# A change to a kernel

A Trainium2 kernel in raw Bass. Each change is traced through the code before it is run; then its result is given, and at the end why.

## The inputs

From the reference program:

~~~python
kernel_name = 'mk_dlrm_tower_d1_rec_r8_937e51'
~~~

The reference program's inputs, by name, type and shape:

~~~text
r_dense_features: float32 [512, 128]
ids: int32 [512, 26]
tbl_0: float32 [1250, 128]
tbl_1: float32 [1000, 128]
tbl_2: float32 [1250, 128]
tbl_3: float32 [125000, 128]
tbl_4: float32 [12500, 128]
tbl_5: float32 [1250, 128]
tbl_6: float32 [1000, 128]
tbl_7: float32 [1000, 128]
tbl_8: float32 [12500, 128]
tbl_9: float32 [12500, 128]
tbl_10: float32 [1000, 128]
tbl_11: float32 [1250, 128]
tbl_12: float32 [12500, 128]
tbl_13: float32 [1000, 128]
tbl_14: float32 [12500, 128]
tbl_15: float32 [1000, 128]
tbl_16: float32 [1000, 128]
tbl_17: float32 [1250, 128]
tbl_18: float32 [12500, 128]
tbl_19: float32 [12500, 128]
tbl_20: float32 [1250, 128]
tbl_21: float32 [1000, 128]
tbl_22: float32 [1000, 128]
tbl_23: float32 [12500, 128]
tbl_24: float32 [1000, 128]
tbl_25: float32 [1000, 128]
W_top1: float32 [607, 512]
b_top1: float32 [512]
W_top2: float32 [512, 256]
b_top2: float32 [256]
W_top3: float32 [256, 1]
~~~

## The kernel

This version passes the check below.

~~~python
from contextlib import ExitStack
import numpy as np
import concourse.bass as bass
from concourse import mybir
ALU = mybir.AluOpType
ACT = mybir.ActivationFunctionType
F32 = mybir.dt.float32
F32R = mybir.dt.float32r
I32 = mybir.dt.int32
U32 = mybir.dt.uint32
P = 128
BATCH, DIM, TABLES = 512, 128, 26
TILES = BATCH // P
FEATURES = TABLES + 1
H1, H2 = 512, 256
ROWS = [1250, 1000, 1250, 125000, 12500, 1250, 1000, 1000, 12500, 12500, 1000, 1250, 12500,
        1000, 12500, 1000, 1000, 1250, 12500, 12500, 1250, 1000, 1000, 12500, 1000, 1000]
ONEHOT = [1, 6, 7, 10, 13, 15, 16, 21, 22, 24, 25]
GATHERED = [t for t in range(TABLES) if t not in ONEHOT]
NOH, NG = len(ONEHOT), len(GATHERED)
CHUNKS = 8
PADDED_ROWS = P * CHUNKS
PARTS = 2
SLOT_FEATURE = [0] + [1 + t for t in ONEHOT] + [1 + t for t in GATHERED]
SLOTS = 32
REACH = FEATURES // 2
VECTORS = REACH + 1
QUADS = P // 4
UNITS = [(0, 8, 0), (8, 8, 1), (16, 8, 0), (24, 8, 1)]
REGION_BANKS = [2, 2]
BLOCKS = 4
CLASSES = -(-VECTORS // BLOCKS)
SCALAR_MOVES = (2, 3)
GROUP = 4
GROUPS = [list(range(g, min(g + GROUP, NG))) for g in range(0, NG, GROUP)]
RING = 4
GROUP_BEHIND = {1: 1, 3: 1, 4: 1, 6: 1, 7: 1, 9: 1, 10: 1}
LANDED_BEFORE_NEXT = (0, 1, 2, 3)
WARM_UP = 24
HALVES = 2
SPREAD_REGION = {"vector": 0, "scalar": 1}
SCALAR_CHUNKS = 1
FILL = 30
def class_vectors(k):
    return min(BLOCKS, VECTORS - BLOCKS * k)
def block_partitions(r):
    return 32 * sum(class_vectors(k) > r for k in range(CLASSES))
def plan_steps():
    groups = [("group", t, g) for t in range(TILES) for g in range(len(GROUPS))]
    def take(t, n):
        out = [x for x in groups[:n] if x[1] <= t]
        del groups[:len(out)]
        return out
    def front(i):
        return [("cast", i, 0)] if i < NOH else []
    def rest(i):
        return [("bcast", i), ("mark", i, 0), ("cast", i, 1), ("mark", i, 1)] if i < NOH else []
    steps = front(0) + rest(0) + front(1) + rest(1)
    for i in range(NOH):
        steps += front(i + 2) + [("onehot", i)] + rest(i + 2)
        if i == 0:
            steps.append(("dense",))
        steps += take(TILES, GROUP_BEHIND.get(i, 0))
    def grams(t):
        return take(t, len(GROUPS)) + [("gram", t, u) for u in range(len(UNITS))]
    def layers(t):
        return [("layer1", t, 0), ("layer1", t, 1), ("layer2", t)]
    steps += grams(0) + grams(1) + layers(0) + layers(1)
    steps += grams(2) + layers(2) + grams(3) + layers(3)
    return steps + [("turn",)]
STEPS = plan_steps()
def plan_ring():
    number, emptied_by = {}, {}
    for s in STEPS:
        if s[0] not in ("bcast", "cast", "mark", "gram"):
            number[s] = len(number)
            emptied_by[s] = "scalar"
            if s[0] == "layer2" or (s[0] == "layer1" and s[2] == 1) or (s[0] == "group" and s[1] > 1 and s[2] % 2):
                emptied_by[s] = "vector"
    return number, emptied_by
USE, EMPTIED_BY = plan_ring()
USES = sorted(USE, key=USE.get)
def emptied(engine, last_use):
    return sum(EMPTIED_BY[s] == engine for s in USES[:last_use + 1])
def build(nc, dense, ids_cols, ids_rows, tables, w_pairs, w_dense_a, w_dense_b, b1, w2, b2, w3, out):
    ctx = ExitStack()
    with ctx:
        def sb(name, shape, dt=F32):
            return ctx.enter_context(nc.sbuf_tensor(name, shape, dt))
        def sem(name):
            return ctx.enter_context(nc.semaphore(name))
        idx = sb("idx", [P, TILES * TABLES], I32)
        ids_in = sb("ids_in", [NOH, BATCH], I32)
        ids_r = sb("ids_r", [NOH, BATCH], F32R)
        pick = sb("pick", [NOH, NOH], F32R)
        row = sb("row", [P, CHUNKS])
        minus_row = sb("minus_row", [P, CHUNKS])
        ident = sb("ident", [P, P])
        dense_sb = sb("dense_sb", [P, TILES, DIM])
        gath = sb("gath", [P, 2, NG, DIM])
        xT = sb("xT", [P, TILES, QUADS, 4, SLOTS])
        table = sb("table", [P, 3, CHUNKS * DIM])
        parts = sb("parts", [P, 2, PARTS, CHUNKS * DIM], F32R)
        distance = sb("distance", [P, 2, BATCH])
        onehot = sb("onehot", [P, 2, CHUNKS, BATCH], F32R)
        overlaid = sb("overlaid", [P, REACH], I32)
        stage = sb("stage", [P, 2, 4, VECTORS, QUADS])
        pairs = sb("pairs", [P, 2, BLOCKS, P])
        wp = sb("wp", [P, BLOCKS, H1])
        wd = sb("wd", [P, 3, H1])
        denseT = sb("denseT", [P, BATCH])
        b1_sb = sb("b1_sb", [P, H1 // P])
        w2_sb = sb("w2_sb", [P, H1 // P, H2])
        b2_bc = sb("b2_bc", [P, H2])
        w3_bc = sb("w3_bc", [P, H2])
        h1T = sb("h1T", [P, 2, H1 // P, P])
        h2 = sb("h2", [P, H2])
        h2w = sb("h2w", [P, H2])
        y = sb("y", [P, TILES])
        y_rows = sb("y_rows", [TILES, P])
        bank = [ctx.enter_context(nc.psum_tensor(f"bank{i}", [P, 512], F32)) for i in range(RING)]
        gram = [ctx.enter_context(nc.psum_tensor(f"gram{i}", [P, 4 * banks, P], F32))
                for i, banks in enumerate(REGION_BANKS)]
        idx_loaded = sem("idx_loaded")
        ids_loaded = sem("ids_loaded")
        ids_rounded = sem("ids_rounded")
        pick_ready = sem("pick_ready")
        bcast_full = sem("bcast_full")
        table_loaded = [sem(f"table_loaded{i}") for i in range(NOH)]
        dense_loaded = sem("dense_loaded")
        wd_loaded = sem("wd_loaded")
        wp_loaded = sem("wp_loaded")
        b1_loaded = sem("b1_loaded")
        w2_loaded = sem("w2_loaded")
        b2_loaded = sem("b2_loaded")
        w3_loaded = sem("w3_loaded")
        rows_in = [[sem(f"rows_in{p}_{g}") for g in range(len(GROUPS))] for p in range(2)]
        ident_zeroed = sem("ident_zeroed")
        ident_ready = sem("ident_ready")
        row_ready = sem("row_ready")
        minus_row_ready = sem("minus_row_ready")
        pads_zeroed = sem("pads_zeroed")
        wd_summed = sem("wd_summed")
        distance_ready = sem("distance_ready")
        onehots_ready = {"scalar": sem("onehots_by_scalar"), "vector": sem("onehots_by_vector")}
        high_ready = sem("high_ready")
        parts_ready = sem("parts_ready")
        half_used = sem("half_used")
        bank_full = sem("bank_full")
        freed = {"scalar": sem("freed_by_scalar"), "vector": sem("freed_by_vector")}
        gram_full = sem("gram_full")
        base_copied = sem("base_copied")
        mask_filled = sem("mask_filled")
        mask_ready = sem("mask_ready")
        staged = sem("staged")
        moved = {"scalar": sem("moved_by_scalar"), "vector": sem("moved_by_vector")}
        denseT_copied = sem("denseT_copied")
        h2_biased = sem("h2_biased")
        y_ready = sem("y_ready")
        y_turned = sem("y_turned")
        y_stored = sem("y_stored")
        block = ctx.enter_context(nc.Block())
        @block.sync
        def _(sp):
            sp.dma_start(idx[:], ids_cols).then_inc(idx_loaded, 16)
            def load_table(i):
                if i >= 3:
                    sp.wait_ge(parts_ready, HALVES * (i - 2))
                sp.dma_start(table[:, i % 3, :], tables[ONEHOT[i]].rearrange("(p c) d -> p (c d)", c=CHUNKS)
                             ).then_inc(table_loaded[i], 16)
            load_table(0)
            load_table(1)
            sp.dma_start(dense_sb[:], dense).then_inc(dense_loaded, 16)
            load_table(2)
            sp.dma_start(wd[:, 0, :], w_dense_a).then_inc(wd_loaded, 16)
            sp.dma_start(wd[:, 1, :], w_dense_b).then_inc(wd_loaded, 16)
            for i in range(3, NOH):
                load_table(i)
            full = sum(block_partitions(r) == P for r in range(BLOCKS))
            last = block_partitions(BLOCKS - 1)
            sp.dma_start(wp[:, 0:full, :], w_pairs[:, 0:full, :]).then_inc(wp_loaded, 16)
            sp.dma_start(wp[0:last, full:BLOCKS, :], w_pairs[0:last, full:BLOCKS, :]).then_inc(wp_loaded, 16)
            sp.dma_start(b1_sb[:], b1).then_inc(b1_loaded, 16)
            sp.dma_start(w2_sb[:], w2).then_inc(w2_loaded, 16)
            sp.dma_start(b2_bc[:], b2.broadcast_to([P, H2])).then_inc(b2_loaded, 16)
            sp.dma_start(w3_bc[:], w3.broadcast_to([P, H2])).then_inc(w3_loaded, 16)
            sp.wait_ge(y_turned, 1)
            sp.dma_start(out.rearrange("(t p) o -> t (p o)", t=TILES), y_rows[:]).then_inc(y_stored, 16)
            sp.wait_ge(y_stored, 16)
        @block.gpsimd
        def _(pool):
            nc.gpsimd.memset(ident[:], 0.0).then_inc(ident_zeroed, 1)
            pool.wait_ge(ident_zeroed, 1)
            nc.gpsimd.affine_select(out=ident[:], in_=ident[:], compare_op=ALU.not_equal, fill=1.0, base=0,
                                    pattern=[[-1, P]], channel_multiplier=1).then_inc(ident_ready, 1)
            nc.gpsimd.iota(row[:], [[1, CHUNKS]], base=0, channel_multiplier=CHUNKS,
                           allow_small_or_imprecise_dtypes=True).then_inc(row_ready, 1)
            nc.gpsimd.iota(minus_row[:], [[-1, CHUNKS]], base=0, channel_multiplier=-CHUNKS,
                           allow_small_or_imprecise_dtypes=True).then_inc(minus_row_ready, 1)
            mask = overlaid[0:32, :]
            nc.gpsimd.memset(mask, 1).then_inc(mask_filled, 1)
            pool.wait_ge(mask_filled, 1)
            nc.gpsimd.affine_select(out=mask, in_=mask, compare_op=ALU.is_gt, fill=0.0, base=0,
                                    pattern=[[-1, REACH]], channel_multiplier=1).then_inc(mask_filled, 1)
            pool.wait_ge(mask_filled, 2)
            nc.gpsimd.affine_select(out=mask, in_=mask, compare_op=ALU.is_ge, fill=0.0, base=REACH,
                                    pattern=[[1, REACH]], channel_multiplier=-1).then_inc(mask_filled, 1)
            pool.wait_ge(idx_loaded, 16)
            for t in range(TILES):
                for g, group in enumerate(GROUPS):
                    if t >= 2:
                        pool.wait_ge(bank_full, USE[("group", t - 2, g)] + 1)
                    for s in group:
                        nc.gpsimd.indirect_dma_start(
                            gath[:, t % 2, s, :], None, tables[GATHERED[s]],
                            bass.IndirectOffsetOnAxis(
                                idx[:, t * TABLES + GATHERED[s]:t * TABLES + GATHERED[s] + 1].bitcast(U32), 0),
                        ).then_inc(rows_in[t % 2][g], 16)
                    if g in LANDED_BEFORE_NEXT:
                        pool.wait_ge(rows_in[t % 2][g], 16 * len(group) * (t // 2 + 1))
        def unit_columns(s, first, n):
            _, t, u = s
            first_quad, quads, region = UNITS[u]
            return (stage[:, t % 2, :, 0:n, first_quad:first_quad + quads],
                    gram[region][:, 0:quads, 0:4 * FEATURES].rearrange("p q (j c) -> p j c q", j=4)[:, :, first:first + n, :])
        def bcast_bank(i, engine):
            n = BATCH // P
            return gram[SPREAD_REGION[engine]][:, i % 2 * n:i % 2 * n + n, :].rearrange("p a b -> p (a b)")
        def half_chunks(half):
            n = CHUNKS // HALVES
            chunks = list(range(half * n, half * n + n))
            return chunks[:n - SCALAR_CHUNKS], chunks[n - SCALAR_CHUNKS:]
        def half_columns(half):
            n = CHUNKS * DIM // HALVES
            return slice(half * n, half * n + n)
        def moves(t, classes):
            for k in classes:
                for j in range(4):
                    n = class_vectors(k)
                    yield (pairs[32 * k:32 * k + 32, t % 2, 0:n, QUADS * j:QUADS * j + QUADS],
                           stage[32 * j:32 * j + 32, t % 2, j, BLOCKS * k:BLOCKS * k + n, :])
        def feature_bank(s):
            src = bank[USE[s] % RING]
            if s[0] == "dense":
                return (xT[:, :, :, :, 0].rearrange("p t q j -> p t j q"),
                        src[:].rearrange("p (t j q) -> p t j q", t=TILES, j=4))
            if s[0] == "onehot":
                return (xT[:, :, :, :, 1 + s[1]].rearrange("p t q j -> p t j q"),
                        src[:].rearrange("p (t j q) -> p t j q", t=TILES, j=4))
            _, t, g = s
            s0, n = 1 + NOH + GROUPS[g][0], len(GROUPS[g])
            return (xT[:, t, :, :, s0:s0 + n].rearrange("p q j s -> p s j q"),
                    src[:, 0:n * P].rearrange("p (s j q) -> p s j q", s=n, j=4))
        def hidden(s):
            _, t, half = s
            for n in range(H1 // P // HALVES):
                c = half * (H1 // P // HALVES) + n
                yield h1T[:, t % 2, c, :], bank[USE[s] % RING][:, n * P:(n + 1) * P], b1_sb[:, c:c + 1]
        @block.scalar
        def _(act):
            act.dma_start(ids_in[:], ids_rows).then_inc(ids_loaded, 16)
            act.wait_ge(ident_ready, 1)
            nc.scalar.copy(pick[:], ident[0:NOH, 0:NOH]).then_inc(pick_ready, 1)
            act.wait_ge(ids_loaded, 16)
            nc.scalar.copy(ids_r[:], ids_in[:]).then_inc(ids_rounded, 1)
            act.wait_ge(minus_row_ready, 1)
            for s in STEPS:
                if s in USE and EMPTIED_BY[s] == "scalar":
                    act.wait_ge(bank_full, USE[s] + 1)
                if s[0] == "cast":
                    _, i, half = s
                    act.wait_ge(table_loaded[i], 16)
                    if i >= 2:
                        if half == 0:
                            act.wait_ge(half_used, i - 1)
                        else:
                            act.wait_ge(bank_full, USE[("onehot", i - 2)] + 1)
                    c = half_columns(half)
                    nc.scalar.copy(parts[:, i % 2, 0, c], table[:, i % 3, c]).then_inc(high_ready, 1)
                elif s[0] == "mark":
                    _, i, half = s
                    if half == 0:
                        act.wait_ge(bcast_full, i + 1)
                    for k, c in enumerate(half_chunks(half)[1]):
                        n = (HALVES * i + half) * SCALAR_CHUNKS + k
                        if n >= 2:
                            act.wait_ge(onehots_ready["scalar"], n - 1)
                        nc.scalar.activation(distance[:, n % 2, :], bcast_bank(i, "scalar"), ACT.Abs,
                                             bias=minus_row[:, c:c + 1]).then_inc(distance_ready, 1)
                        act.wait_ge(distance_ready, n + 1)
                        nc.scalar.activation(onehot[:, i % 2, c, :], distance[:, n % 2, :], ACT.Relu, bias=1.0,
                                             scale=-1.0).then_inc(onehots_ready["scalar"], 1)
                elif s[0] == "gram":
                    n = len(UNITS) * s[1] + s[2]
                    act.wait_ge(gram_full, n + 1)
                    t, u = s[1:]
                    if t >= 2 and u == 0:
                        act.wait_ge(moved["vector"], t - 1)
                    dst, src = unit_columns(s, REACH, VECTORS)
                    nc.scalar.copy(dst, src).then_inc(base_copied, 1)
                    if u == len(UNITS) - 1:
                        if t >= 2:
                            act.wait_ge(bank_full, USE[("layer1", t - 2, 1)] + 1)
                        act.wait_ge(staged, n + 1)
                        for dst, src in moves(t, SCALAR_MOVES):
                            last = nc.scalar.copy(dst, src)
                        last.then_inc(moved["scalar"], 1)
                elif s[0] == "layer1" and EMPTIED_BY[s] == "scalar":
                    if s == ("layer1", 0, 0):
                        act.wait_ge(b1_loaded, 16)
                    if s[1] >= 2:
                        act.wait_ge(bank_full, USE[("layer2", s[1] - 2)] + 1)
                    for dst, src, bias in hidden(s):
                        last = nc.scalar.activation(dst, src, ACT.Relu, bias=bias)
                    last.then_inc(freed["scalar"], 1)
                elif s[0] == "turn":
                    nc.scalar.copy(y_rows[:], bank[USE[s] % RING][0:TILES, 0:P]).then_inc(y_turned, 1)
                elif s in USE and EMPTIED_BY[s] == "scalar":
                    if s[0] == "dense":
                        nc.scalar.copy(denseT[:], bank[USE[s] % RING][:]).then_inc(denseT_copied, 1)
                    dst, src = feature_bank(s)
                    nc.scalar.copy(dst, src).then_inc(freed["scalar"], 1)
        @block.vector
        def _(dve):
            nc.vector.memset(xT[:, :, :, :, FEATURES:SLOTS], 0.0).then_inc(pads_zeroed, 1)
            dve.wait_ge(row_ready, 1)
            dve.wait_ge(mask_filled, 3)
            for j in range(1, 4):
                nc.vector.tensor_copy(overlaid[32 * j:32 * j + 32, :], overlaid[0:32, :]).then_inc(mask_ready, 1)
            for s in STEPS:
                if s in USE and EMPTIED_BY[s] == "vector":
                    dve.wait_ge(bank_full, USE[s] + 1)
                if s[0] == "cast":
                    _, i, half = s
                    dve.wait_ge(high_ready, HALVES * i + half + 1)
                    c = half_columns(half)
                    nc.vector.tensor_tensor(parts[:, i % 2, 1, c], table[:, i % 3, c],
                                            parts[:, i % 2, 0, c].bitcast(F32), ALU.subtract).then_inc(parts_ready, 1)
                elif s[0] == "mark":
                    _, i, half = s
                    if half == 0:
                        dve.wait_ge(bcast_full, i + 1)
                    for c in half_chunks(half)[0]:
                        last = nc.vector.tensor_scalar(onehot[:, i % 2, c, :], bcast_bank(i, "vector"),
                                                       row[:, c:c + 1], None, ALU.is_equal)
                    last.then_inc(onehots_ready["vector"], 1)
                elif s[0] == "gram":
                    n = len(UNITS) * s[1] + s[2]
                    if n == 0:
                        dve.wait_ge(mask_ready, 3)
                    t, u = s[1:]
                    dve.wait_ge(base_copied, n + 1)
                    dst, src = unit_columns(s, 0, REACH)
                    mask = overlaid[:].unsqueeze(1).unsqueeze(3).broadcast_to([P, 4, REACH, UNITS[u][1]])
                    nc.vector.copy_predicated(dst, mask, src).then_inc(staged, 1)
                    if u == len(UNITS) - 1:
                        if t >= 2:
                            dve.wait_ge(bank_full, USE[("layer1", t - 2, 1)] + 1)
                        dve.wait_ge(staged, n + 1)
                        for dst, src in moves(t, [k for k in range(CLASSES) if k not in SCALAR_MOVES]):
                            last = nc.vector.tensor_copy(dst, src)
                        last.then_inc(moved["vector"], 1)
                elif s[0] == "layer1" and EMPTIED_BY[s] == "vector":
                    if s == ("layer1", 0, 1):
                        dve.wait_ge(b1_loaded, 16)
                    if s[1] >= 2:
                        dve.wait_ge(bank_full, USE[("layer2", s[1] - 2)] + 1)
                    for dst, src, bias in hidden(s):
                        last = nc.vector.tensor_scalar(dst, src, bias, 0.0, ALU.add, ALU.max)
                    last.then_inc(freed["vector"], 1)
                elif s[0] == "layer2":
                    t = s[1]
                    if t == 0:
                        dve.wait_ge(b2_loaded, 16)
                        dve.wait_ge(w3_loaded, 16)
                    else:
                        dve.wait_ge(y_ready, t)
                    nc.vector.tensor_tensor(h2[:], bank[USE[s] % RING][:, 0:H2], b2_bc[:], ALU.add
                                            ).then_inc(freed["vector"], 1)
                    dve.wait_ge(freed["vector"], emptied("vector", USE[s]))
                    nc.vector.scalar_tensor_tensor(out=h2w[:], in0=h2[:], scalar=0.0, in1=w3_bc[:], op0=ALU.max,
                                                   op1=ALU.mult, accum_out=y[:, t:t + 1]).then_inc(y_ready, 1)
                elif s in USE and EMPTIED_BY[s] == "vector":
                    dst, src = feature_bank(s)
                    nc.vector.tensor_copy(dst, src).then_inc(freed["vector"], 1)
                if s == ("dense",):
                    dve.wait_ge(wd_loaded, 32)
                    nc.vector.tensor_tensor(wd[:, 2, :], wd[:, 0, :], wd[:, 1, :], ALU.add).then_inc(wd_summed, 1)
        @block.tensor
        def _(pe):
            def wait_emptied(last_use):
                for engine in freed:
                    if emptied(engine, last_use):
                        pe.wait_ge(freed[engine], emptied(engine, last_use))
            pe.wait_ge(ident_ready, 1)
            for _ in range(WARM_UP):
                nc.tensor.transpose(bank[0][:, 0:P], ident[:], ident[:])
            for s in STEPS:
                if s in USE:
                    dst = bank[USE[s] % RING]
                    if USE[s] >= RING:
                        wait_emptied(USE[s] - RING)
                if s[0] == "bcast":
                    i = s[1]
                    if i == 0:
                        pe.wait_ge(pick_ready, 1)
                        pe.wait_ge(ids_rounded, 1)
                    for engine in SPREAD_REGION:
                        last = nc.tensor.matmul(bcast_bank(i, engine), pick[:, i:i + 1].broadcast_to([NOH, P]),
                                                ids_r[:], start=True, stop=True)
                    last.then_inc(bcast_full, 1)
                if s[0] == "dense":
                    pe.wait_ge(dense_loaded, 16)
                    for t in range(TILES):
                        last = nc.tensor.transpose(dst[:, t * P:(t + 1) * P], dense_sb[:, t, :], ident[:])
                    last.then_inc(bank_full, 1)
                elif s[0] == "onehot":
                    i = s[1]
                    for c in range(CHUNKS):
                        if c % (CHUNKS // HALVES) == 0:
                            half = HALVES * i + c // (CHUNKS // HALVES)
                            pe.wait_ge(onehots_ready["scalar"], SCALAR_CHUNKS * (half + 1))
                            pe.wait_ge(onehots_ready["vector"], half + 1)
                            pe.wait_ge(parts_ready, half + 1)
                        for part in range(PARTS):
                            last = nc.tensor.matmul(dst[:], parts[:, i % 2, part, c * DIM:(c + 1) * DIM],
                                                    onehot[:, i % 2, c, :],
                                                    start=(c == 0 and part == 0),
                                                    stop=(c == CHUNKS - 1 and part == PARTS - 1))
                        if c == CHUNKS // HALVES - 1:
                            last.then_inc(half_used, 1)
                    last.then_inc(bank_full, 1)
                elif s[0] == "group":
                    _, t, g = s
                    pe.wait_ge(rows_in[t % 2][g], 16 * len(GROUPS[g]) * (t // 2 + 1))
                    for n, slot in enumerate(GROUPS[g]):
                        last = nc.tensor.transpose(dst[:, n * P:(n + 1) * P], gath[:, t % 2, slot, :], ident[:])
                    last.then_inc(bank_full, 1)
                elif s[0] == "gram":
                    _, t, u = s
                    n = len(UNITS) * t + u
                    if n == 0:
                        pe.wait_ge(pads_zeroed, 1)
                    if u == 0:
                        wait_emptied(max(USE[x] for x in USE if x[0] in ("dense", "onehot") or
                                         (x[0] == "group" and x[1] == t)))
                    first_quad, quads, region = UNITS[u]
                    earlier = [m for m in range(n) if UNITS[m % len(UNITS)][2] == region]
                    if earlier:
                        pe.wait_ge(staged, earlier[-1] + 1)
                    for q in range(quads):
                        quad = xT[:, t, first_quad + q, :, :]
                        last = nc.tensor.matmul(gram[region][:, q, 0:4 * FEATURES], quad, quad[:, :, 0:FEATURES],
                                                start=True, stop=True)
                    last.then_inc(gram_full, 1)
                elif s[0] == "layer1":
                    _, t, half = s
                    if t == 0:
                        pe.wait_ge(wd_summed, 1)
                        pe.wait_ge(denseT_copied, 1)
                        pe.wait_ge(wp_loaded, 32)
                    if (t, half) == (TILES - 1, 0):
                        for _ in range(FILL):
                            nc.tensor.transpose(dst[:, 0:P], ident[:], ident[:])
                    for engine in moved:
                        pe.wait_ge(moved[engine], t + 1)
                    for n in range(H1 // P // HALVES):
                        h = slice((half * (H1 // P // HALVES) + n) * P, (half * (H1 // P // HALVES) + n + 1) * P)
                        to = dst[:, n * P:(n + 1) * P]
                        nc.tensor.matmul(to, wd[:, 2, h], denseT[:, t * P:(t + 1) * P], start=True, stop=False)
                        for r in range(BLOCKS):
                            k = block_partitions(r)
                            last = nc.tensor.matmul(to, wp[0:k, r, h], pairs[0:k, t % 2, r, :],
                                                    start=False, stop=(r == BLOCKS - 1))
                    last.then_inc(bank_full, 1)
                elif s[0] == "layer2":
                    t = s[1]
                    if t == 0:
                        pe.wait_ge(w2_loaded, 16)
                    for c in range(H1 // P):
                        if c % (H1 // P // HALVES) == 0:
                            half = ("layer1", t, c // (H1 // P // HALVES))
                            pe.wait_ge(freed[EMPTIED_BY[half]], emptied(EMPTIED_BY[half], USE[half]))
                        last = nc.tensor.matmul(dst[:, 0:H2], h1T[:, t % 2, c, :], w2_sb[:, c, :],
                                                start=(c == 0), stop=(c == H1 // P - 1))
                    last.then_inc(bank_full, 1)
                elif s[0] == "turn":
                    pe.wait_ge(y_ready, TILES)
                    nc.tensor.matmul(dst[0:TILES, 0:P], y[:], ident[:], start=True, stop=True).then_inc(bank_full, 1)
def pair_rows():
    first = np.cumsum([0] + [FEATURES - 1 - f for f in range(FEATURES - 1)])
    rows = np.full((P, BLOCKS), -1)
    for m in range(VECTORS):
        for slot in range(FEATURES):
            column = m if m < slot <= m + REACH and m < REACH else m + REACH
            if (slot - column) % FEATURES in range(1, REACH + 1):
                lo, hi = sorted((SLOT_FEATURE[slot], SLOT_FEATURE[column]))
                rows[32 * (m // BLOCKS) + slot, m % BLOCKS] = DIM + first[lo] + hi - lo - 1
    assert sorted(rows[rows >= 0]) == list(range(DIM, DIM + FEATURES * REACH))
    return rows
def kernel(**inputs):
    import concourse.bacc as bacc
    from concourse.bass_utils import run_bass_kernel_spmd
    w1 = np.asarray(inputs["W_top1"])
    ids = np.asarray(inputs["ids"])
    rows = pair_rows()
    w_pairs = np.zeros((P, BLOCKS, H1), w1.dtype)
    w_pairs[rows >= 0] = w1[rows[rows >= 0]]
    arrays = {
        "dense": np.asarray(inputs["r_dense_features"]).reshape(TILES, P, DIM).transpose(1, 0, 2),
        "ids_cols": ids.reshape(TILES, P, TABLES).transpose(1, 0, 2).reshape(P, TILES * TABLES),
        "ids_rows": ids.T[ONEHOT],
        **{f"tbl_{t}": np.asarray(inputs[f"tbl_{t}"]) for t in GATHERED},
        **{f"tbl_{t}": np.pad(np.asarray(inputs[f"tbl_{t}"]), ((0, PADDED_ROWS - ROWS[t]), (0, 0))) for t in ONEHOT},
        "w_pairs": w_pairs,
        "w_dense_a": w1[:DIM],
        "w_dense_b": w1[-DIM:],
        "b1": np.asarray(inputs["b_top1"]).reshape(H1 // P, P).T,
        "w2": np.asarray(inputs["W_top2"]).reshape(H1 // P, P, H2).transpose(1, 0, 2),
        "b2": np.asarray(inputs["b_top2"]).reshape(1, H2),
        "w3": np.asarray(inputs["W_top3"]).reshape(1, H2),
    }
    arrays = {f"in_{k}": np.ascontiguousarray(v) for k, v in arrays.items()}
    nc = bacc.Bacc("TRN2", target_bir_lowering=False, num_devices=1)
    aps = {k[3:]: nc.dram_tensor(k, v.shape, mybir.dt.from_np(v.dtype), kind="ExternalInput").ap()
           for k, v in arrays.items()}
    out = nc.dram_tensor("out", (BATCH, 1), F32, kind="ExternalOutput").ap()
    build(nc, aps["dense"], aps["ids_cols"], aps["ids_rows"], [aps[f"tbl_{t}"] for t in range(TABLES)],
          aps["w_pairs"], aps["w_dense_a"], aps["w_dense_b"], aps["b1"], aps["w2"], aps["b2"], aps["w3"], out)
    return run_bass_kernel_spmd(nc, [arrays], core_ids=[0]).results[0]["out"]
~~~

## The check

Each version is built for the chip and then run in the instruction-level simulator with its race detector on. The run must end, and the outputs must be finite and agree with the reference within bounds. A version can fail by a data race, a semaphore race, a deadlock, NaN or inf, wrong values, a read of memory that it has not written, or a refusal by the build. The simulator fills memory that was never written with NaN and refuses most reads of bytes that still belong to an earlier tile. The race detector takes semaphore waits and drains, with what follows from them, as order. Queue order serves between TensorE's matmuls and transposes, except in the row-tile case below; on another engine it does not order a compute instruction's write after an earlier compute instruction's read, whatever the distance. It also counts as data races, when nothing orders them, two engines on one PSUM bank and 32-partition quadrant, reads included; two matmuls from different row tiles of one tiling mode into one bank and quadrant; and two Pool instructions in which different Q7 cores both read or both write the same 16 partitions, the cores being counted from each operand's start partition. A wait on an engine's compute instruction covers its earlier compute instructions. Most reads of SBUF or PSUM bytes last written under another tensor's name are refused, padding included.

## Change 1, to the kernel above

~~~diff
--- before.py
+++ after.py
@@ -15,7 +15,7 @@
 H1, H2 = 512, 256
 ROWS = [1250, 1000, 1250, 125000, 12500, 1250, 1000, 1000, 12500, 12500, 1000, 1250, 12500,
         1000, 12500, 1000, 1000, 1250, 12500, 12500, 1250, 1000, 1000, 12500, 1000, 1000]
-ONEHOT = [1, 6, 7, 10, 13, 15, 16, 21, 22, 24, 25]
+ONEHOT = [1, 6, 7, 10, 13, 15, 16, 21, 22, 24]
 GATHERED = [t for t in range(TABLES) if t not in ONEHOT]
 NOH, NG = len(ONEHOT), len(GATHERED)
 CHUNKS = 8
@@ -34,13 +34,14 @@
 GROUP = 4
 GROUPS = [list(range(g, min(g + GROUP, NG))) for g in range(0, NG, GROUP)]
 RING = 4
-GROUP_BEHIND = {1: 1, 3: 1, 4: 1, 6: 1, 7: 1, 9: 1, 10: 1}
-LANDED_BEFORE_NEXT = (0, 1, 2, 3)
-WARM_UP = 24
+GROUP_BEHIND = {1: 1, 2: 1, 3: 1, 4: 1, 6: 1, 7: 1, 8: 1, 9: 1}
+LANDED_BEFORE_NEXT = 3
+WARM_UP = 9
 HALVES = 2
 SPREAD_REGION = {"vector": 0, "scalar": 1}
 SCALAR_CHUNKS = 1
-FILL = 30
+FILL = 10
+GATHER_TILES = 3
 def class_vectors(k):
     return min(BLOCKS, VECTORS - BLOCKS * k)
 def block_partitions(r):
@@ -55,18 +56,21 @@
         return [("cast", i, 0)] if i < NOH else []
     def rest(i):
         return [("bcast", i), ("mark", i, 0), ("cast", i, 1), ("mark", i, 1)] if i < NOH else []
-    steps = front(0) + rest(0) + front(1) + rest(1)
+    steps = [("bcast", 0), ("mark", 0, 0), ("cast", 0, 0), ("mark", 0, 1), ("cast", 0, 1)]
+    steps += front(1) + rest(1)
     for i in range(NOH):
         steps += front(i + 2) + [("onehot", i)] + rest(i + 2)
         if i == 0:
             steps.append(("dense",))
         steps += take(TILES, GROUP_BEHIND.get(i, 0))
     def grams(t):
-        return take(t, len(GROUPS)) + [("gram", t, u) for u in range(len(UNITS))]
-    def layers(t):
-        return [("layer1", t, 0), ("layer1", t, 1), ("layer2", t)]
-    steps += grams(0) + grams(1) + layers(0) + layers(1)
-    steps += grams(2) + layers(2) + grams(3) + layers(3)
+        return [("gram", t, u) for u in range(len(UNITS))]
+    def layer1(t):
+        return [("layer1", t, 0), ("layer1", t, 1)]
+    steps += take(1, 2 * len(GROUPS)) + grams(0) + grams(1)
+    steps += layer1(0) + take(2, 4) + [("layer2", 0)] + grams(2)
+    steps += take(3, 2) + layer1(1) + take(3, 1) + [("layer2", 1)] + take(3, 1) + grams(3)
+    steps += layer1(2) + [("layer1", 3, 0), ("layer2", 2), ("layer1", 3, 1), ("layer2", 3)]
     return steps + [("turn",)]
 STEPS = plan_steps()
 def plan_ring():
@@ -97,7 +101,7 @@
         minus_row = sb("minus_row", [P, CHUNKS])
         ident = sb("ident", [P, P])
         dense_sb = sb("dense_sb", [P, TILES, DIM])
-        gath = sb("gath", [P, 2, NG, DIM])
+        gath = sb("gath", [P, GATHER_TILES, NG, DIM])
         xT = sb("xT", [P, TILES, QUADS, 4, SLOTS])
         table = sb("table", [P, 3, CHUNKS * DIM])
         parts = sb("parts", [P, 2, PARTS, CHUNKS * DIM], F32R)
@@ -134,7 +138,7 @@
         w2_loaded = sem("w2_loaded")
         b2_loaded = sem("b2_loaded")
         w3_loaded = sem("w3_loaded")
-        rows_in = [[sem(f"rows_in{p}_{g}") for g in range(len(GROUPS))] for p in range(2)]
+        rows_in = [[sem(f"rows_in{p}_{g}") for g in range(len(GROUPS))] for p in range(TILES)]
         ident_zeroed = sem("ident_zeroed")
         ident_ready = sem("ident_ready")
         row_ready = sem("row_ready")
@@ -208,16 +212,15 @@
             pool.wait_ge(idx_loaded, 16)
             for t in range(TILES):
                 for g, group in enumerate(GROUPS):
-                    if t >= 2:
-                        pool.wait_ge(bank_full, USE[("group", t - 2, g)] + 1)
+                    if t >= GATHER_TILES:
+                        pool.wait_ge(bank_full, USE[("group", t - GATHER_TILES, g)] + 1)
                     for s in group:
                         nc.gpsimd.indirect_dma_start(
-                            gath[:, t % 2, s, :], None, tables[GATHERED[s]],
+                            gath[:, t % GATHER_TILES, s, :], None, tables[GATHERED[s]],
                             bass.IndirectOffsetOnAxis(
                                 idx[:, t * TABLES + GATHERED[s]:t * TABLES + GATHERED[s] + 1].bitcast(U32), 0),
-                        ).then_inc(rows_in[t % 2][g], 16)
-                    if g in LANDED_BEFORE_NEXT:
-                        pool.wait_ge(rows_in[t % 2][g], 16 * len(group) * (t // 2 + 1))
+                        ).then_inc(rows_in[t][g], 16)
+                    pool.wait_ge(rows_in[t][g], 16 * LANDED_BEFORE_NEXT)
         def unit_columns(s, first, n):
             _, t, u = s
             first_quad, quads, region = UNITS[u]
@@ -259,10 +262,6 @@
         @block.scalar
         def _(act):
             act.dma_start(ids_in[:], ids_rows).then_inc(ids_loaded, 16)
-            act.wait_ge(ident_ready, 1)
-            nc.scalar.copy(pick[:], ident[0:NOH, 0:NOH]).then_inc(pick_ready, 1)
-            act.wait_ge(ids_loaded, 16)
-            nc.scalar.copy(ids_r[:], ids_in[:]).then_inc(ids_rounded, 1)
             act.wait_ge(minus_row_ready, 1)
             for s in STEPS:
                 if s in USE and EMPTIED_BY[s] == "scalar":
@@ -322,7 +321,12 @@
                     nc.scalar.copy(dst, src).then_inc(freed["scalar"], 1)
         @block.vector
         def _(dve):
-            nc.vector.memset(xT[:, :, :, :, FEATURES:SLOTS], 0.0).then_inc(pads_zeroed, 1)
+            dve.wait_ge(ident_ready, 1)
+            nc.vector.tensor_copy(pick[:], ident[0:NOH, 0:NOH]).then_inc(pick_ready, 1)
+            nc.vector.memset(xT[:, 0, :, :, FEATURES:SLOTS], 0.0).then_inc(pads_zeroed, 1)
+            dve.wait_ge(ids_loaded, 16)
+            nc.vector.tensor_copy(ids_r[:], ids_in[:]).then_inc(ids_rounded, 1)
+            nc.vector.memset(xT[:, 1:TILES, :, :, FEATURES:SLOTS], 0.0).then_inc(pads_zeroed, 1)
             dve.wait_ge(row_ready, 1)
             dve.wait_ge(mask_filled, 3)
             for j in range(1, 4):
@@ -409,6 +413,9 @@
                         last = nc.tensor.matmul(bcast_bank(i, engine), pick[:, i:i + 1].broadcast_to([NOH, P]),
                                                 ids_r[:], start=True, stop=True)
                     last.then_inc(bcast_full, 1)
+                    if i == 0:
+                        for _ in range(FILL):
+                            nc.tensor.transpose(bank[0][:, 0:P], ident[:], ident[:])
                 if s[0] == "dense":
                     pe.wait_ge(dense_loaded, 16)
                     for t in range(TILES):
@@ -432,15 +439,15 @@
                     last.then_inc(bank_full, 1)
                 elif s[0] == "group":
                     _, t, g = s
-                    pe.wait_ge(rows_in[t % 2][g], 16 * len(GROUPS[g]) * (t // 2 + 1))
+                    pe.wait_ge(rows_in[t][g], 16 * len(GROUPS[g]))
                     for n, slot in enumerate(GROUPS[g]):
-                        last = nc.tensor.transpose(dst[:, n * P:(n + 1) * P], gath[:, t % 2, slot, :], ident[:])
+                        last = nc.tensor.transpose(dst[:, n * P:(n + 1) * P], gath[:, t % GATHER_TILES, slot, :], ident[:])
                     last.then_inc(bank_full, 1)
                 elif s[0] == "gram":
                     _, t, u = s
                     n = len(UNITS) * t + u
                     if n == 0:
-                        pe.wait_ge(pads_zeroed, 1)
+                        pe.wait_ge(pads_zeroed, 2)
                     if u == 0:
                         wait_emptied(max(USE[x] for x in USE if x[0] in ("dense", "onehot") or
                                          (x[0] == "group" and x[1] == t)))
@@ -459,9 +466,6 @@
                         pe.wait_ge(wd_summed, 1)
                         pe.wait_ge(denseT_copied, 1)
                         pe.wait_ge(wp_loaded, 32)
-                    if (t, half) == (TILES - 1, 0):
-                        for _ in range(FILL):
-                            nc.tensor.transpose(dst[:, 0:P], ident[:], ident[:])
                     for engine in moved:
                         pe.wait_ge(moved[engine], t + 1)
                     for n in range(H1 // P // HALVES):
~~~

### Trace

1. The diff, hunk by hunk.
- `ONEHOT` loses table 25: NOH=10, NG=16, four groups of four.
- Constants: `GROUP_BEHIND`, `LANDED_BEFORE_NEXT = 3`, `WARM_UP` 9, `FILL` 10, `GATHER_TILES` 3.
- `plan_steps`: a new start order for table 0, and a new interleave of groups, grams, layer1 and layer2.
- `gath` has 3 tile slots; `rows_in` has 4x4 semaphores.
- Pool: the slot is t%3, reuse is guarded from t=3, and each group is followed by a wait at 48.
- `pick` and `ids_r` are now written by VectorE; the xT pad memset is split in two.
- PE: 10 filler transposes into bank[0] after bcast 0; group waits 64; the pads wait is 2; the late filler is gone.

2. Do the slots and shapes hold? `SLOT_FEATURE` has 1+10+16=27 entries. Group 3 has s0=1+10+12=23 and n=4, so it ends at 27=FEATURES. Its source is 4*128=512 columns, one bank. Table 25 is now gathered unpadded, and `kernel` builds both arrays from the same lists. `pair_rows` follows `SLOT_FEATURE`. The shapes agree.

3. Does SBUF fit? Bytes per partition: idx 416, ids_in and ids_r 4096, pick 40, row and minus_row 64, ident 512, dense_sb 2048, gath 3*16*512=24576, xT 65536, table 12288, parts 16384, distance 4096, onehot 32768, overlaid 52, stage 14336, pairs 4096, wp 8192, wd 6144, denseT 2048, b1 16, w2 4096, b2 and w3 2048, h1T 4096, h2 and h2w 2048, y 16, y_rows 512. The sum is 210524. The Trainium skill's SBUF page leaves about 208 KiB after the descriptor scratch. The margin is about 2,300 bytes, more than rounding up a few small tensors takes. PSUM is still 4+4 banks.

4. Step list. One group follows each of onehot 1,2,3,4,6,7,8,9: eight, so tiles 0 and 1 are complete. `take(1, 8)` then sees only t=2 and t=3 groups and returns nothing. `take(2,4)` gives tile 2; takes of 2, 1 and 1 give tile 3 before grams(3). USE: onehot0=0, dense=1, onehot1=2, group(0,0)=3, group(0,3)=9, group(1,3)=18, layer1(0)=19,20, tile 2 groups 21-24, layer2(0)=25, group(3,0..1)=26,27, layer1(1)=28,29, group(3,2)=30, layer2(1)=31, group(3,3)=32, layer1(2)=33,34, layer1(3,0)=35, layer2(2)=36, layer1(3,1)=37, layer2(3)=38, turn=39. Nothing is missing.

5. Can the new order deadlock? ScalarE, VectorE and PE walk the same STEPS. PE at USE 35 needs USE 31 emptied, an earlier step. layer2(2) at 36 needs layer1(2,1)=34. gram(3,0) needs everything through 32 emptied, all earlier. Pool's t=3 group g waits for USE of group(0,g)+1, values 4, 6, 8, 10, and tile 0 needs nothing from tile 3. No cycle appears.

6. Are `stage`, `pairs` and `h1T` safe with layer1(1) now after gram(2)? Stage slot 0 is rewritten at gram(2,0). PE ran layer1(0) first with `pe.wait_ge(moved[engine], t + 1)` for both engines, and ScalarE waits `gram_full` 9, so the tile 0 moves are over. For gram(3), layer1(1) supplied moved>=2. Pairs slot 0 at t=2 waits for layer1(0,1), value 21; slot 1 at t=3 waits for layer1(1,1), value 30. h1T slot 0 at t=2 waits for layer2(0), value 26, and slot 1 at t=3 for layer2(1), value 32. Every overwrite has its wait.

7. Table 0 start: bcast, mark, cast, mark, cast. `high_ready` still counts 1, 2 and the distance index n still 0, 1. mark(0,0) waits `bcast_full` 1. PE onehot 0 wants scalar 1 then 2, vector 1 then 2, parts 1 then 2, all still issued. bcast 0 uses the first bank of each region, bcast 1 the second.

8. Removed ScalarE block: its waits were ident_ready and ids_loaded. ScalarE reads neither ident nor ids_in later. VectorE now carries `dve.wait_ge(ident_ready, 1)` and `dve.wait_ge(ids_loaded, 16)`. Are the copies legal? fp32 to F32R and int32 to F32R, SBUF to SBUF, all starting at partition 0; VectorE converts int32 through fp32, exact for these ids. PE waits `pick_ready` and `ids_rounded`. The neighbouring memsets touch only xT pads, tile 0 and tiles 1-3 separately. `pads_zeroed` reaches 2 and PE waits 2.

9. Filler: bank[0] is written by PE after bcast 0. Its first reader follows onehot 0 (USE 0, start=True), issued later on PE. ScalarE and VectorE are then reading gram banks, so no bank is shared.

10. `gath` reuse: t=3 writes slot 0 after `bank_full` for group (0,g). PE had waited `rows_in[0][g]` at 64, so the four earlier DMA writes and the transposes that read them are ordered before. t=2 takes a fresh slot.

11. The wait in the gather loop. For t=0, g=0 Pool issues four `indirect_dma_start`, each `.then_inc(rows_in[t][g], 16)`, with nothing between them. Then `pool.wait_ge(rows_in[t][g], 16 * LANDED_BEFORE_NEXT)`, that is 48. The maximum is 64. Which increments meet 48? DMA 0,1,2 can, but so can 0,1,3 or 1,2,3, and even partial counts from all four. Could one queue order them? The skill's DMA page says that nothing orders DMAs across the 16 engines, and that an intermediate value of a shared semaphore does not tell which bytes landed. So queue order closes nothing.

12. Does anything later order the fourth increment with that wait? No: PE's wait at 64 is on another engine and does not precede Pool's. The old code waited 16*len(group), 64 or 48 for the three-table group, always the full count issued so far. Here all groups have four members, so the same shortfall occurs in all 16 (t,g) trips, the last at t=3, g=3. No data depends on this wait, since it only throttles issue; so bytes stay right. It is still a wait that different increments can meet.

13. Weighing: space, order, operand types and buffer reuse are closed. The remaining fault is the 48-of-64 wait, present on every schedule and first met at tile 0 group 0. The forecast is a semaphore race. The doubt is whether the detector orders DMAs of one Pool queue, or overlooks a wait on which no data relies; then the version would pass.

Verdict before the run: it fails with a semaphore race (chance of passing: 30 in 100).

### Result

The version failed with a semaphore race.

~~~text
SemaphoreRace: Pool (I-111) waits for semaphore $122 rows_in0_0 >= 48, which can be met by Pool (I-99) (incremented it to 16), Pool (I-102) (incremented it to 32), Pool (I-105) (incremented it to 48) and also by Pool (I-102) (incremented it to 32), Pool (I-105) (incremented it to 48), Pool (I-108) (incremented it to 64): on hardware the wait may pass after either.
~~~

## Trying a fix

Step 11 of the trace found this fault: Pool (I-111) waits for 48 on rows_in0_0, while I-99, I-102, I-105 and I-108 bring it to 64. As step 12 adds, all 16 groups share it. The first three gathers need a semaphore that the fourth does not touch; waiting for 64 would undo the early release.

~~~diff
--- before.py
+++ after.py
@@ -140,4 +140,5 @@
         w3_loaded = sem("w3_loaded")
         rows_in = [[sem(f"rows_in{p}_{g}") for g in range(len(GROUPS))] for p in range(TILES)]
+        tail_in = [[sem(f"tail_in{p}_{g}") for g in range(len(GROUPS))] for p in range(TILES)]
         ident_zeroed = sem("ident_zeroed")
         ident_ready = sem("ident_ready")
@@ -215,10 +216,11 @@
                     if t >= GATHER_TILES:
                         pool.wait_ge(bank_full, USE[("group", t - GATHER_TILES, g)] + 1)
-                    for s in group:
+                    for n, s in enumerate(group):
+                        landed = rows_in[t][g] if n < LANDED_BEFORE_NEXT else tail_in[t][g]
                         nc.gpsimd.indirect_dma_start(
                             gath[:, t % GATHER_TILES, s, :], None, tables[GATHERED[s]],
                             bass.IndirectOffsetOnAxis(
                                 idx[:, t * TABLES + GATHERED[s]:t * TABLES + GATHERED[s] + 1].bitcast(U32), 0),
-                        ).then_inc(rows_in[t][g], 16)
+                        ).then_inc(landed, 16)
                     pool.wait_ge(rows_in[t][g], 16 * LANDED_BEFORE_NEXT)
         def unit_columns(s, first, n):
@@ -440,5 +442,6 @@
                 elif s[0] == "group":
                     _, t, g = s
-                    pe.wait_ge(rows_in[t][g], 16 * len(GROUPS[g]))
+                    pe.wait_ge(rows_in[t][g], 16 * LANDED_BEFORE_NEXT)
+                    pe.wait_ge(tail_in[t][g], 16 * (len(GROUPS[g]) - LANDED_BEFORE_NEXT))
                     for n, slot in enumerate(GROUPS[g]):
                         last = nc.tensor.transpose(dst[:, n * P:(n + 1) * P], gath[:, t % GATHER_TILES, slot, :], ident[:])
~~~

Each rows_in semaphore now ends at 48, so Pool's wait needs all three gathers; tail_in ends at 16. TensorE waits for both before its transposes, and their bank_full increment still orders the reuse of gath slot 0 at tile 3. Sixteen semaphores are added, under 100 declared in all, within the 256 on the core, of which some are reserved. No SBUF is added. The remaining risk is a second fault in the new step order or in the moved copies, which the first message could have hidden. Chance of passing: 88 in 100.

The patched version passed the check.

The pass confirms that the wait at 48 is no longer ambiguous and that the moved copies and new step order hold in the simulator; the patched version was not run on a chip. The patch cures the fault: Pool still goes on once three gathers have landed, and the fourth may still be in flight. It costs 16 further semaphores and one more TensorE wait per group, and its loop covers all 16 groups. No run tested the change's other hunks alone.

## Why change 1 failed

The rule comes from the message: different increments must not be able to meet one wait. An increment that the wait does not count is safe when it is ordered after the wait, or after the increments that the wait counts. The fourth gather's increment is ordered after neither, since the gather is issued before the wait and nothing holds it behind the first three. The Trainium skill's DMA page gives the ground: DMAs sharing a semaphore finish in no fixed order.

Before the change `16 * len(group) * (t // 2 + 1)` asked for everything issued so far on that semaphore, so one set alone could meet it.

On a chip the ambiguous pass is real, but by the printed code the bytes stay right. Pool reads none of the rows, and PE's wait at 64 covers all four before the transposes. Only the throttle loosens, since up to four gathers of a group may be unfinished rather than one. Whether that could overfill the descriptor ring is not run.

The trace in hindsight. Steps 11 and 12 decided it and hold in their conclusion.

Step 12 is false in "The old code waited 16*len(group), 64 or 48". That holds for tiles 0 and 1; the factor `(t // 2 + 1)` makes it 128 or 96 for tiles 2 and 3. Its conclusion, the full count issued so far, stands.

The SBUF sum of 210524 and the USE numbers recount correctly. The result settles the doubt in step 13: one Pool queue does not order the gathers' increments, and a wait on which no data relies is still checked. The patched version's pass agrees with the closings in steps 2 to 10 as far as the simulator goes.

To carry over. When a change lets a wait on a semaphore shared by several in-flight DMAs pass below the total issued, check which subsets of increments can reach that value. This holds even if no data depends on the wait. A "first n landed" throttle needs the later DMAs on another semaphore, unless their increments are ordered after the wait or after the increments that it counts.
